# A change to a kernel

A Trainium2 kernel in raw Bass for eight cores. Each change is traced through the code before it is run; then its result is given, and at the end why.

## The inputs

From the reference program:

~~~python
kernel_name = 'mk_sandwich_d1_jaxref_1024_2e4949'
def setup_inputs(seed: int = 0):
    np.random.seed(seed)
    _w = jnp.asarray
    def _L0_attn_setup():
        import jax, jax.numpy as jnp
        import numpy as np
        HID, H, B, T = (1024, 16, 4, 2048)
        D = HID // H
        BETA_MIN, BETA_MAX, EPS = (0.8, 0.999, 1e-06)
        def _rope_cache(T, D):
            inv_freq = 1.0 / 10000.0 ** (jnp.arange(0, D, 2, dtype=jnp.float32) / D)
            t = jnp.arange(T, dtype=jnp.float32)
            freqs = t[:, None] * inv_freq[None, :]
            emb = jnp.concatenate([freqs, freqs], axis=-1)
            return (jnp.cos(emb)[None, :, None, :], jnp.sin(emb)[None, :, None, :])
        def _apply_rope(u, cos, sin):
            u1, u2 = jnp.split(u, 2, axis=-1)
            rot = jnp.concatenate([-u2, u1], axis=-1)
            return u * cos + rot * sin
        def _phi(u):
            return jax.nn.elu(u) + 1.0
        key = jax.random.key(seed)
        ks = jax.random.split(key, 8)
        s = 1.0 / np.sqrt(HID)
        x = jax.random.normal(ks[0], (B, T, HID), dtype=jnp.float32)
        Wq = jax.random.normal(ks[1], (HID, HID), dtype=jnp.float32) * s
        Wk = jax.random.normal(ks[2], (HID, HID), dtype=jnp.float32) * s
        Wv = jax.random.normal(ks[3], (HID, HID), dtype=jnp.float32) * s
        Wb = jax.random.normal(ks[4], (H, HID), dtype=jnp.float32) * s
        bb = jnp.full((H,), float(np.log(0.95 / 0.05)), dtype=jnp.float32)
        Wo = jax.random.normal(ks[5], (HID, HID), dtype=jnp.float32) * s
        bo = jnp.zeros((HID,), dtype=jnp.float32)
        scale = jnp.ones((HID,), dtype=jnp.float32)
        return {'x': x, 'Wq': Wq, 'Wk': Wk, 'Wv': Wv, 'Wb': Wb, 'bb': bb, 'Wo': Wo, 'bo': bo, 'scale': scale}
    _L0_attn_in = _L0_attn_setup()
    def _L0_ffn_setup():
        import jax, jax.numpy as jnp
        import numpy as np
        DIM = 1024
        HIDDEN = 3072
        SCALE = 1.0 / 127.0
        def _dequant(w_int, dtype):
            return w_int.astype(dtype) * jnp.asarray(SCALE, dtype)
        key = jax.random.key(seed)
        k_x, k_g, k_u, k_d = jax.random.split(key, 4)
        x = jax.random.normal(k_x, (4, 2048, DIM), dtype=jnp.float32)
        w_gate = jax.random.randint(k_g, (HIDDEN, DIM), -127, 128, dtype=jnp.int32)
        w_up = jax.random.randint(k_u, (HIDDEN, DIM), -127, 128, dtype=jnp.int32)
        w_down = jax.random.randint(k_d, (DIM, HIDDEN), -127, 128, dtype=jnp.int32)
        return {'x': x, 'w_gate': w_gate, 'w_up': w_up, 'w_down': w_down}
    _L0_ffn_in = _L0_ffn_setup()
    _d = {
        "L0_attn_x": _L0_attn_in["x"],
        "L0_attn_Wq": _L0_attn_in["Wq"],
        "L0_attn_Wk": _L0_attn_in["Wk"],
        "L0_attn_Wv": _L0_attn_in["Wv"],
        "L0_attn_Wb": _L0_attn_in["Wb"],
        "L0_attn_bb": _L0_attn_in["bb"],
        "L0_attn_Wo": _L0_attn_in["Wo"],
        "L0_attn_bo": _L0_attn_in["bo"],
        "L0_attn_scale": _L0_attn_in["scale"],
        "L0_ffn_w_gate": _L0_ffn_in["w_gate"],
        "L0_ffn_w_up": _L0_ffn_in["w_up"],
        "L0_ffn_w_down": _L0_ffn_in["w_down"],
    }
    _x0 = _d["L0_attn_x"]
    _d["L0_attn_x"] = jax.random.normal(jax.random.fold_in(jax.random.key(seed), 1), (32, 2048, 1024), dtype=_x0.dtype)
    del _x0
    return _d
~~~

## The kernel

This version passes the check below. Parts that the changes do not touch are left out, as marked.

~~~python
import math
import numpy as np
from contextlib import ExitStack
import concourse.bass as bass
import concourse.mybir as mybir
F32 = mybir.dt.float32
BF16 = mybir.dt.bfloat16
F32R = mybir.dt.float32r
I8 = mybir.dt.int8
AF = mybir.ActivationFunctionType
ALU = mybir.AluOpType
AX = mybir.AxisListType
H, D = 16, 64
# ... lines 14 to 20 left out
SPLIT = 128
FIRST, LAST = 8320, 229375
def build_core_program(n_seq=4, tiles_per_seq=4):
# ... lines 24 to 55 left out
    def sem(name):
        return ctx.enter_context(nc.semaphore(name))
    def sems(name, n):
        return [sem(f"{name}{i}") for i in range(n)]
    HM = sbt("hm", [128, 12288])
    XN1 = sbt("xn1T", [128, 2, 8, TILE], F32R)
    XN2T = sbt("xn2T", [128, 2, 8, TILE], BF16)
    QB = sbt("qb", [128, 4, HID])
    KB = sbt("kb", [128, 4, HID])
    VB = sbt("vb", [128, 4, HID])
# ... lines 66 to 79 left out
    utri_r = sbt("utri_s", [128, 128], F32R)
    iden = sbt("iden_s", [128, 128])
    wbt = sbt("wbt", [128, 8, 2, 16], F32R)
    bbt = sbt("bbt", [16, 1])
    bt_ln = sbt("bt_ln", [128, 4, 16])
    bt_P = sbt("bt_P", [128, 4, 16])
    bt_Pi = sbt("bt_Pi", [128, 4, 16])
    bt_PC = sbt("bt_PC", [128, 4, 16])
    den_s = sbt("den_s", [128, 16])
    cpool = sbt("cpool", [128, 8])
    st1 = sbt("st1", [128, 2, 3, 4])
    s1 = sbt("s1", [128, 4, 4])
    sN = sbt("sN", [128, 9, 4])
    c3s = sbt("c3s", [128, 2, 4])
    s4 = sbt("s4", [128, 6, 4])
    ps = ctx.enter_context(nc.psum_tensor("ps", [128, 8, 512], F32))
    utri = utri_r[:].bitcast(F32)
    ones = utri[:, 127:128].broadcast_to([128, 128])
    c_lneps = cpool[:, 0:1]
    c_rmseps = cpool[:, 1:2]
    c_mhalf = cpool[:, 2:3]
    c_mone = cpool[:, 3:4]
    c_invh = cpool[:, 4:5]
    c_s127 = cpool[:, 5:6]
    c_minvh = cpool[:, 6:7]
    const_ld, ln_ld, wb_ld = sem("const_ld"), sem("ln_ld"), sem("wb_ld")
    cs_ld, sc_ld = sem("cs_ld"), sem("sc_ld")
    gu_st, dn_st = sem("gu_st"), sem("dn_st")
    ring_ld = sems("ring_ld", 4)
    xn_ld, xa_ld, x1_st, x1_ld, o_st = (
        sems("xn_ld", 4), sems("xa_ld", 4), sems("x1_st", 4), sems("x1_ld", 4), sems("o_st", 4))
    z_add = sem("z_add")
    x2T_ld = sem("x2T_ld")
    p_ring, p_qkv, p_cum = sem("p_ring"), sem("p_qkv"), sem("p_cum")
    p_kT, p_dS, p_kcz, p_qT, p_sc, p_av = (
        sem("p_kT"), sem("p_dS"), sem("p_kcz"), sem("p_qT"), sem("p_sc"), sem("p_av"))
    p_x1T, p_beta, p_g, p_wo, p_f = (
# ... lines 117 to 123 stand in the diff
        sem("a_n"), sem("a_x2"), sem("a_sil"), sem("a_f"), sem("a_ln4"))
    v_set, v_wb, v_ln1, v_x1, v_beta = (
        sem("v_set"), sem("v_wb"), sem("v_ln1"), sem("v_x1"), sem("v_beta"))
    v_Pi, v_rq, v_rk, v_s0 = sem("v_Pi"), sem("v_rq"), sem("v_rk"), sem("v_s0")
    v_den, v_mask, v_av, v_st = sem("v_den"), sem("v_mask"), sem("v_av"), sem("v_st")
    v_h, v_n, v_x2, v_hm, v_f, v_ln4 = (
        sem("v_h"), sem("v_n"), sem("v_x2"), sem("v_hm"), sem("v_f"), sem("v_ln4"))
    NSET = 9
    NCONST = 3
    def four(ap):
        return ap.rearrange("p (j n) -> p j n", j=4)
    def banks2(b):
        return ps[:, b:b + 2, :].rearrange("p b n -> p (b n)")
    def heads(buf):
        return buf[:].rearrange("p c (h e) -> p c h e", e=D)
    HMb = HM[:].bitcast(BF16).rearrange("p (m u n) -> p m u n", u=2, n=TILE)
    QHL = QB[:].rearrange("p c f -> p (c f)").bitcast(BF16).rearrange(
        "p (c u f) -> p c u f", c=4, u=2)
    JUNK = HM[:, 11264:12288].bitcast(BF16).rearrange("p (i n) -> p i n", i=2)
    JUNKN = AT[:].rearrange("p h n -> p (h n)").bitcast(BF16).rearrange("p (i n) -> p i n", i=4)
    COS = HM[:, 8192:8320].rearrange("p (c e) -> p c e", c=4)
    SIN = HM[:, 8320:8448].rearrange("p (c e) -> p c e", c=4)
    scale_f = SIL[:].rearrange("p i n -> p (i n)")
    RAW = RING[:].rearrange("p s n -> p (s n)").bitcast(F32).rearrange(
        "p (s k n) -> p s k n", s=4, k=2)
    WGU = RING[:].rearrange("p s (w k n) -> p s w k n", w=2, k=8)
    WD = RING[:].rearrange("p s (r n) -> p s r n", r=2)
    qv, kv = heads(QB), heads(KB)
    xch = xd.rearrange("(t c p) f -> t c p f", c=4, p=128)
    och = outd.rearrange("(t c p) f -> t c p f", c=4, p=128)
    def g_base(t):
        return 32 + 68 * t if t >= 0 else 0
    def g_qkv(t, j, kg):
        return g_base(t) + 4 * j + kg
    def g_gu(t, m):
        return g_base(t) + (24 if t + 1 < NT else 0) + m
    def g_wo(t, half, kg):
        return g_base(t) + (48 if t >= 0 else 24) + 4 * half + kg
# ... lines 162 to 198 left out
                    load(g_dn(t, i), wdb_d[i])
    def gpsimd_program(eng):
        def load_xn(n):
            for c in range(4):
                if n >= 3:
                    eng.wait_ge(o_st[c], (n - 2) * DMA)
                elif n == 2:
                    eng.wait_ge(x1_st[c], DMA)
                    eng.wait_ge(v_n, 14 + c + 1)
                    eng.wait_ge(a_n, 12 + c + 1)
                elif n == 1:
                    eng.wait_ge(p_x1T, 2 * c + 2)
                eng.dma_start(out=XS[:, c, :], in_=xch[n, c]).then_inc(xn_ld[c], DMA)
        def store_x1(t):
            for c in range(4):
                eng.wait_ge(v_n, 18 * t + 7 + c + 1)
                eng.dma_start(out=x1_d[t % 2, c], in_=XS[:, c, :]).then_inc(x1_st[c], DMA)
        def load_x1(t, last):
            for c in range(4):
                if last:
                    eng.wait_ge(o_st[c], t * DMA)
                else:
                    eng.wait_ge(x1_st[c], (t + 2) * DMA)
                    eng.wait_ge(v_n, 18 * (t + 1) + 14 + c + 1)
                    eng.wait_ge(a_n, 18 * (t + 1) + 12 + c + 1)
                eng.dma_start(out=XS[:, c, :], in_=x1_d[t % 2, c]).then_inc(x1_ld[c], DMA)
        def store_out(t):
            for c in range(4):
                eng.wait_ge(v_ln4, 9 * t + 5 + c + 1)
                eng.dma_start(out=och[t, c], in_=XS[:, c, :]).then_inc(o_st[c], DMA)
        def add_z(a, c):
            if a % TPS == 0 and c == 0:
                return
            eng.wait_ge(v_den, 28 * a + 7 * c)
            eng.wait_ge(p_kT, 8 * a + 2 * c + 2)
            eng.wait_ge(p_dS, 8 * a + 2 * c + 2)
            eng.dma_start(out=KB[0:1, c, :], in_=RS[127:128, :], accum_op=ALU.add
# ... lines 236 to 242 stand in the diff
            eng.dma_start(out=COS, in_=cos_d[:, ti:ti + 4, :]).then_inc(cs_ld, DMA)
            eng.dma_start(out=SIN, in_=sin_d[:, ti:ti + 4, :]).then_inc(cs_ld, DMA)
        def load_scale(a):
            if a:
                eng.wait_ge(v_hm, 72 * a)
            eng.dma_start(out=scale_f, in_=sc_d[:, :]).then_inc(sc_ld, DMA)
        def load_xa(a):
            for c in range(4):
                if a + 1 < NT:
                    eng.wait_ge(p_x1T, 8 * (a + 1) + 2 * c + 2)
                else:
                    eng.wait_ge(o_st[c], (a - 1) * DMA)
                eng.dma_start(out=XS[:, c, :], in_=xch[a, c]).then_inc(xa_ld[c], DMA)
        def cast_gu(part):
            for m in range(6 * part, 6 * part + 6):
                eng.dma_start(out=wgub_d[m], in_=wgu_d[m]).then_inc(gu_st, DMA)
        def cast_dn(part):
            for i in range(3 * part, 3 * part + 3):
                eng.dma_start(out=wdb_d[i], in_=wd_d[i]).then_inc(dn_st, DMA)
        load_xn(0)
        load_cs(0)
        load_xn(1)
        eng.wait_ge(v_w, 16)
        cast_gu(0)
        for t in range(-1, NT):
            if t >= 0:
                store_x1(t)
            if t >= 1:
                load_x1(t - 1, False)
            if t >= 0 and t + 1 < NT:
                load_cs(t + 1)
            if t >= 1:
                store_out(t - 1)
            if t >= 0 and t + 2 < NT:
                load_xn(t + 2)
            if t + 1 < NT:
                for c in range(4):
# ... lines 280 to 292 left out
    def tensor_program(eng):
        def ring_wait(g):
            eng.wait_ge(ring_ld[g % 4], (g // 4 + 1) * DMA)
        def transposes(src, b0, done):
            for half in range(2):
                for j in range(4):
                    f = half * 4 + j
                    tr = eng.transpose(ps[:, b0 + half, j * 128:(j + 1) * 128],
                                       src[:, f * 128:(f + 1) * 128], iden[:])
                tr.then_inc(done, 1)
# ... lines 303 to 318 left out
        def qkv_bank_free(a, j, c):
            if j:
                prev = [a_q, a_q, a_k, a_k, a_v][j - 1]
# ... lines 322 to 334 left out
            eng.wait_ge(a_beta, 3 * a + 3)
            if a == 1:
                eng.wait_ge(v_h, 12)
            if a >= 2:
                eng.wait_ge(a_f, 4 * (a - 2) + 3)
            bl = bt_ln[:].rearrange("p c h -> p (c h)")
            eng.matmul(ps[:, 4, 0:64], utri, bl, start=True, stop=True)
            eng.matmul(ps[:, 4, 64:128], ones, bl, start=True, stop=True).then_inc(p_cum, 1)
        def gate_up(t, m):
            g, b = g_gu(t, m), 4 + 2 * (m % 2)
            ring_wait(g)
            if m == 0:
                eng.wait_ge(x2T_ld, 8 * (t + 1) * DMA)
                if t == 0:
                    eng.wait_ge(v_h, 12)
                else:
                    eng.wait_ge(a_f, 4 * t)
                    eng.wait_ge(v_f, 4 * t)
                if t + 1 < NT:
                    eng.wait_ge(a_P, 2 * (t + 1) + 2)
            if m >= 2:
                eng.wait_ge(a_sil, 24 * t + m - 1)
            for k in range(8):
                for u in range(2):
                    mm = eng.matmul(ps[:, b, :], WGU[:, g % 4, 0, k, :], XN2T[:, u, k, :],
                                    start=(k + u == 0), stop=(k == 7 and u == 1))
            mm.then_inc(p_g, 1)
            if m >= 2:
                eng.wait_ge(v_hm, 72 * t + 3 * (m - 2) + 1)
            for k in range(8):
                for u in range(2):
                    mm = eng.matmul(ps[:, b + 1, :], WGU[:, g % 4, 1, k, :], XN2T[:, u, k, :],
                                    start=(k + u == 0), stop=(k == 7 and u == 1))
            mm.then_inc(p_ring, 1)
        def kT(a, c):
            if c:
                eng.wait_ge(v_mask, 8 * a + 2 * (c - 1) + 1)
# ... lines 372 to 378 stand in the diff
            b0 = 2 if c else 0
            for h in range(16):
                rows = slice(64 * (h % 2), 64 * (h % 2) + 64)
                mm = eng.matmul(ps[rows, b0, (h // 2) * 64:(h // 2 + 1) * 64],
                                KB[:, c, h * 64:(h + 1) * 64], VB[:, c, h * 64:(h + 1) * 64],
                                start=True, stop=True, tile_position=(0, 64 * (h % 2)))
                if h >= 14:
                    mm.then_inc(p_dS, 1)
        def kcz(a, c):
            eng.wait_ge(a_kT, 8 * a + 2 * c + 2)
            eng.wait_ge(v_ks, 4 * a + c + 1)
            for hh in range(2):
                eng.matmul(ps[:, 2 + hh, :], utri_r[:], KHL32[:, 0, hh * 512:(hh + 1) * 512],
                           start=True, stop=False)
                eng.matmul(ps[:, 2 + hh, :], utri_r[:], KHL32[:, 1, hh * 512:(hh + 1) * 512],
                           start=False, stop=True).then_inc(p_kcz, 1)
        def qT(a, c):
            eng.wait_ge(v_den, 28 * a + 7 * c + 6)
            if c == 0:
                eng.wait_ge(a_dS, 8 * a + 2)
            else:
                eng.wait_ge(v_av, 8 * a + 2 * c)
                if a + 1 < NT:
                    eng.wait_ge(v_x1, 8 * (a + 1) + 2 * c)
            transposes(QB[:, c, :], 0, p_qT)
        def scores(a, c):
            eng.wait_ge(a_kT, 8 * a + 2 * c + 2)
            eng.wait_ge(a_qT, 8 * a + 2 * c + 2)
            if c < 3:
                eng.wait_ge(a_dS, 8 * a + 2 * c + 4)
            else:
                eng.wait_ge(v_den, 28 * a + 28)
            for j in range(8):
                for r in range(2):
                    rows = slice(64 * r, 64 * r + 64)
                    mm = eng.matmul(ps[:, 2 - 2 * r + j // 4, (j % 4) * 128:(j % 4 + 1) * 128],
                                    KF[rows, j, :], QF[rows, j, :], start=True, stop=True)
                    if j == 7:
                        mm.then_inc(p_sc, 1)
        def av(a, c):
# ... lines 419 to 425 left out
            for j in range(8):
                b, sl = j // 4, slice((j % 4) * 128, (j % 4 + 1) * 128)
                eng.matmul(ps[:, b, sl], S2[:, j, :], QF[:, j, :], start=(j % 4 == 0), stop=False,
                           skip_group_check=True)
            for j in range(8):
                b, sl = j // 4, slice((j % 4) * 128, (j % 4 + 1) * 128)
# ... lines 432 to 484 left out
        def wo(a):
            for half in range(2):
                for kg in range(4):
                    i = 24 + 4 * half + kg
                    eng.wait_ge(v_w, 32 * a + i + 1)
                    for c in range(4):
                        if kg == 0:
                            wo_bank_free(a, half, c)
                        for kk in range(2):
                            for u in range(2):
                                mm = eng.matmul(ps[:, 4 * half + c, :],
# ... lines 496 to 502 left out
        def wo_bank_free(a, half, c):
            t = a - 1
            if half == 0:
# ... lines 506 to 512 left out
            elif t < 0:
                if c == 0:
                    eng.wait_ge(a_P, 2 * a + 2)
# ... lines 516 to 519 left out
        def down_block(t, c, mk, g):
            for half in range(2):
                for u in range(2):
                    mm = eng.matmul(ps[:, 2 * c + half, :], HMb[:, mk, u, c * 128:(c + 1) * 128],
                                    WD[:, g % 4, mk % 2, half * 512:(half + 1) * 512],
# ... lines 525 to 581 left out
    def scalar_program(eng):
        def square(junk, src, dst):
            return eng.activation(junk, src, AF.Square, accum_out=dst)
        def weights_1(a, i):
# ... lines 586 to 593 left out
            eng.activation(w_slot(i)[:, 0], RAW[:, g % 4], AF.Identity, scale=float(SPLIT - 1)
# ... lines 595 to 605 left out
        def ln1_rstd(n):
            eng.wait_ge(v_ln1, 8 * n + 3)
            eng.activation(s1[:, 3, :], s1[:, 2, :], AF.Ln, bias=c_lneps, scale=c_minvh
                           ).then_inc(a_ln1, 1)
            eng.wait_ge(a_ln1, 10 * n + 9)
            eng.activation(st1[:, n % 2, 1, :], s1[:, 3, :], AF.Exp, scale=c_mhalf
                           ).then_inc(a_ln1, 1)
        def x1_1(n, c):
            if n >= 1 and c == 0:
                eng.wait_ge(p_ring, g_w(n - 1, 23) + 1)
            for half in range(2):
                eng.wait_ge(p_x1T, 8 * n + 2 * c + half + 1)
                eng.activation(XN1[:, 0, half * 4:half * 4 + 4, c * 128:(c + 1) * 128],
                               four(ps[:, x1_bank(n, c) + half, :]), AF.Identity,
                               scale=float(1.0 / SPLIT)).then_inc(a_x1, 1)
# ... lines 621 to 633 left out
        def beta_logits(n):
            eng.wait_ge(p_beta, 2 * n + 1)
            if n:
                eng.wait_ge(v_den, 28 * n)
            else:
                eng.wait_ge(v_wb, 2)
                eng.wait_ge(v_set, NSET)
            eng.activation(RS[0:16, 0:512], ps[0:16, 2, :], AF.Identity, bias=bbt[:, :]
                           ).then_inc(a_beta, 1)
        def beta(n):
            bl = bt_ln[:].rearrange("p c h -> p (c h)")
            eng.wait_ge(p_beta, 2 * n + 2)
            if n:
                eng.wait_ge(p_cum, n)
            eng.activation(bl, ps[:, 3, 0:64], AF.Exp, scale=c_mone).then_inc(a_beta, 1)
            eng.wait_ge(v_beta, 3 * n + 3)
            eng.activation(bl, bl, AF.Ln).then_inc(a_beta, 1)
        def evict(a, j):
            buf = [QB, KB, VB][j // 2]
            done = [a_q, a_k, a_v][j // 2]
            if j == 0 and a:
                eng.wait_ge(x2T_ld, 8 * a * DMA)
            if j == 4 and a >= 2:
                eng.wait_ge(v_ln4, 9 * (a - 1))
            for c in range(4):
                if c < 3:
                    eng.wait_ge(p_qkv, 18 * a + 3 * j + c + 1)
                else:
                    eng.wait_ge(p_ring, g_qkv(a - 1, j, 3) + 1)
                eng.activation(buf[:, c, (j % 2) * 512:(j % 2 + 1) * 512], ps[:, c, :],
                               AF.Identity).then_inc(done, 1)
        def decay(a):
            eng.wait_ge(p_cum, a + 1)
            if a:
                eng.wait_ge(v_den, 28 * a)
                eng.wait_ge(v_st, 16 * a)
            eng.activation(bt_P[:].rearrange("p c h -> p (c h)"), ps[:, 4, 0:64], AF.Exp
# ... lines 671 to 684 stand in the diff
                eng.activation(KF[:, half * 4:half * 4 + 4, :], four(ps[:, 2 + half, :]),
                               AF.Identity).then_inc(a_kT, 1)
        def keys_hi(a, c):
            if a or c:
                eng.wait_ge(z_add, z_count(a, c) * DMA)
            if c:
                eng.wait_ge(p_av, 8 * a + 2 * c)
            eng.activation(KHL32[:, 0, :], KB[:, c, :], AF.Identity).then_inc(a_ks, 1)
        def qT_evict(a, c):
            for half in range(2):
                eng.wait_ge(p_qT, 8 * a + 2 * c + half + 1)
                eng.activation(QF[:, half * 4:half * 4 + 4, :], four(ps[:, half, :]),
                               AF.Identity).then_inc(a_qT, 1)
        def dS_evict(a, c):
            b0 = 2 if c else 0
            eng.wait_ge(p_dS, 8 * a + 2 * c + 2)
            if c >= 2:
                eng.wait_ge(v_st, 16 * a + 4 * (c - 1))
            elif a:
                eng.wait_ge(v_st, 16 * a - 4 + 4 * c)
            eng.activation(DS[:, c % 2, :, :].rearrange("p j e -> p (j e)"), ps[:, b0, :],
                           AF.Identity).then_inc(a_dS, 2)
        def av_hi(a, c):
            for b in range(2):
                eng.wait_ge(p_av, 8 * a + 2 * c + b + 1)
                eng.activation(QBr[:, c, 4 * b:4 * b + 4, :], four(ps[:, b, :]), AF.Identity,
                               scale=float(1.0 / SPLIT)).then_inc(a_av, 1)
        def attention_slice(a, m):
            c = m // 5
            if m % 5 == 0 and c:
                av_hi(a, c - 1)
            if m % 5 == 0 and c < 4:
                if c == 0:
                    dS_evict(a, 0)
                kT_evict(a, c)
            if m % 5 == 1 and c < 4:
                keys_hi(a, c)
# ... lines 722 to 736 left out
        def silu(t, m):
# ... lines 738 to 741 left out
            eng.activation(SIL[:, m % 2, :], ps[:, 4 + 2 * (m % 2), :], AF.Silu, scale=c_s127
# ... lines 743 to 759 left out
        def ln4_rstd(t):
            eng.wait_ge(v_ln4, 9 * t + 3)
            eng.activation(s4[:, 4, :], s4[:, 3, :], AF.Ln, bias=c_lneps, scale=c_minvh
                           ).then_inc(a_ln4, 1)
            eng.wait_ge(a_ln4, 10 * t + 5)
            eng.activation(s4[:, 4, :], s4[:, 4, :], AF.Exp, scale=c_mhalf).then_inc(a_ln4, 1)
        def ln4_scale(t, c):
            if c == 0:
                eng.wait_ge(v_ln4, 9 * t + 5)
            eng.activation(VB[:, c, :], VB[:, c, :], AF.Identity, bias=s4[:, 5, c:c + 1],
                           scale=s4[:, 4, c:c + 1]).then_inc(a_ln4, 1)
        def norms(a):
            n, v = 18 * a, 18 * a
            for c in range(4):
                eng.wait_ge(v_h, 12 * a + 8 + c + 1)
                square(JUNKN[:, c, :], KB[:, c, :], sN[:, 0, c:c + 1]).then_inc(a_n, 1)
            eng.wait_ge(a_n, n + 4)
            eng.activation(sN[:, 1, :], sN[:, 0, :], AF.Ln, bias=c_rmseps, scale=c_invh
                           ).then_inc(a_n, 1)
            eng.wait_ge(a_n, n + 5)
            eng.activation(sN[:, 1, :], sN[:, 1, :], AF.Exp, scale=c_mhalf).then_inc(a_n, 1)
            for c in range(4):
                eng.wait_ge(v_n, v + c + 1)
                square(JUNKN[:, c, :], KB[:, c, :], sN[:, 3, c:c + 1]).then_inc(a_n, 1)
            eng.wait_ge(v_n, v + 6)
            eng.activation(sN[:, 5, :], sN[:, 4, :], AF.Ln, bias=c_lneps, scale=c_minvh
                           ).then_inc(a_n, 1)
            eng.wait_ge(a_n, n + 11)
            eng.activation(sN[:, 5, :], sN[:, 5, :], AF.Exp, scale=c_mhalf).then_inc(a_n, 1)
            for c in range(4):
                eng.wait_ge(v_n, v + 7 + c + 1)
                square(JUNKN[:, c, :], XS[:, c, :], sN[:, 3, c:c + 1]).then_inc(a_n, 1)
            eng.wait_ge(v_n, v + 14)
            eng.activation(sN[:, 8, :], sN[:, 4, :], AF.Ln, bias=c_lneps, scale=c_minvh
                           ).then_inc(a_n, 1)
            eng.wait_ge(a_n, n + 17)
            eng.activation(sN[:, 8, :], sN[:, 8, :], AF.Exp, scale=c_mhalf).then_inc(a_n, 1)
        def project(a):
            t = a - 2
            for i in range(24):
                if 1 <= i < 23:
                    weights_1(a, i + 1)
                if t >= 0:
                    if i == 0:
                        for c in range(3):
                            ln4_square(t, c)
                    if i == 1:
                        ln4_square(t, 3)
                    if i == 2:
                        ln4_rstd(t)
# ... lines 810 to 825 stand in the diff
                      ).then_inc(wb_ld, DMA)
        for dst, src in [(bbt[:, :], bb_d[:, :]), (RS[:, 128:256], u_d[:, :]),
                         (iden[:], id_d[:, :])]:
            eng.dma_start(out=dst, in_=src).then_inc(const_ld, DMA)
        eng.dma_start(out=bo_f[:], in_=bof_d[:, :]).then_inc(ln_ld, DMA)
        eng.wait_ge(v_set, NSET)
        for c in range(4):
            ln1_sums(0, c)
        ln1_rstd(0)
        for c in range(4):
            x1_1(0, c)
        beta_logits(0)
        beta(0)
        for i in range(2):
            weights_1(0, i)
        for t in range(-1, NT):
            a, n = t + 1, t + 2
            if t >= 1:
                f_evict(t - 1)
            if a < NT:
                project(a)
            elif t >= 1:
                for c in range(4):
                    ln4_square(t - 1, c)
                ln4_rstd(t - 1)
                for c in range(4):
                    ln4_scale(t - 1, c)
            for m in range(24):
                if t >= 0:
                    silu(t, m)
                if a < NT:
                    attention_slice(a, m)
                    if m in (21, 22):
                        weights_1(a, m + 3)
                if n < NT:
                    front_slice(n, m)
            if a < NT:
# ... lines 863 to 876 left out
    def vector_program(eng):
        def nvar(out, total, sq, done, n):
            eng.scalar_tensor_tensor(out, total, 1.0 / HID, total, ALU.mult, ALU.mult
                                     ).then_inc(done, 1)
            eng.wait_ge(done, n + 1)
            eng.tensor_tensor(out, out, sq, ALU.subtract).then_inc(done, 1)
        def ln1_stats(n):
            eng.wait_ge(a_ln1, 10 * n + 8)
            eng.tensor_scalar(st1[:, n % 2, 0, :], s1[:, 0, :], 1.0 / HID, None, ALU.mult
                              ).then_inc(v_ln1, 1)
            nvar(s1[:, 2, :], s1[:, 0, :], s1[:, 1, :], v_ln1, 8 * n + 1)
            eng.wait_ge(a_ln1, 10 * n + 10)
            eng.scalar_tensor_tensor(st1[:, n % 2, 2, :], st1[:, n % 2, 0, :], -1.0,
                                     st1[:, n % 2, 1, :], ALU.mult, ALU.mult).then_inc(v_ln1, 1)
        def weights_2(a, i):
            g = g_w(a, i)
            eng.wait_ge(a_w, 32 * a + i + 1)
            eng.scalar_tensor_tensor(w_slot(i)[:, 1], RAW[:, g % 4], float(SPLIT),
                                     w_slot(i)[:, 0], ALU.mult, ALU.subtract).then_inc(v_w, 1)
        def ln1_apply(n, c):
            eng.tensor_scalar(XS[:, c, :], XS[:, c, :], st1[:, n % 2, 0, c:c + 1],
                              st1[:, n % 2, 1, c:c + 1], ALU.subtract, ALU.mult
                              ).then_inc(v_ln1, 1)
        def x1_2(n, c):
            for half in range(2):
                sl = slice(half * 4, half * 4 + 4)
                eng.wait_ge(a_x1, 8 * n + 2 * c + half + 1)
                eng.scalar_tensor_tensor(XN1[:, 1, sl, c * 128:(c + 1) * 128],
                                         XN1[:, 0, sl, c * 128:(c + 1) * 128], float(1 - SPLIT),
                                         four(ps[:, x1_bank(n, c) + half, :]), ALU.mult, ALU.add
                                         ).then_inc(v_x1, 1)
        def x2_lo(a):
            for c in range(4):
                eng.wait_ge(a_x2, 4 * a + c + 1)
                eng.tensor_tensor(QHL[:, c, 1, :], KB[:, c, :], QHL[:, c, 0, :], ALU.subtract
                                  ).then_inc(v_x2, 1)
        def beta(n):
            eng.wait_ge(a_beta, 3 * n + 2)
            eng.tensor_scalar(bt_ln[:], bt_ln[:], 1.0, None, ALU.add).then_inc(v_beta, 1)
            eng.wait_ge(v_beta, 3 * n + 1)
            eng.reciprocal(bt_ln[:], bt_ln[:]).then_inc(v_beta, 1)
            eng.wait_ge(v_beta, 3 * n + 2)
            eng.tensor_scalar(bt_ln[:], bt_ln[:], 0.8, 0.999, ALU.max, ALU.min
# ... lines 920 to 932 stand in the diff
                if i < 2:
# ... lines 934 to 940 stand in the diff
                        eng.wait_ge(p_ring, g_dn(a - 2, 11) + 1)
                eng.tensor_tensor(sa, lo, cosb, ALU.mult).then_inc(done, 1)
            if step == 1:
                eng.tensor_tensor(sb, lo, sinb, ALU.mult).then_inc(done, 1)
            if step == 2:
                eng.wait_ge(done, n + 2)
                eng.tensor_tensor(lo, hi, sinb, ALU.mult).then_inc(done, 1)
            if step == 3:
                eng.wait_ge(done, n + 3)
                eng.tensor_tensor(hi, hi, cosb, ALU.mult).then_inc(done, 1)
            if step == 4:
                eng.tensor_tensor(lo, sa, lo, ALU.subtract).then_inc(done, 1)
# ... lines 953 to 961 stand in the diff
            sm = HM[:, s0 + 2048:s0 + 4096].rearrange("p (c h e) -> p c h e", c=4, e=D)
            eng.wait_ge(a_phi, 4 * a + i + 1)
            eng.scalar_tensor_tensor(buf[:, :, hs, :], buf[:, :, hs, :], 0.0, sm, ALU.max,
# ... lines 965 to 971 stand in the diff
                              ALU.mult).then_inc(v_rk, 1)
        def inverse_decay(a):
            eng.wait_ge(a_P, 2 * a + 1)
            eng.reciprocal(bt_Pi[:].rearrange("p c h -> p (c h)"),
                           bt_P[:].rearrange("p c h -> p (c h)")).then_inc(v_Pi, 1)
        def zero_state(a):
            if a % TPS == 0:
                if a:
                    eng.wait_ge(v_st, 16 * a)
                eng.memset(S2[:, :, :], 0.0).then_inc(v_s0, 1)
        def keys_lo(a, c):
            eng.wait_ge(a_ks, 4 * a + c + 1)
            eng.tensor_tensor(KHL32[:, 1, :], KB[:, c, :], KHL32[:, 0, :], ALU.subtract
                              ).then_inc(v_ks, 1)
# ... lines 986 to 992 stand in the diff
                                  QB[:, c, hh * 512:(hh + 1) * 512], ps[:, 2 + hh, :], ALU.mult
                                  ).then_inc(v_den, 1)
            eng.wait_ge(v_den, n + 2)
            eng.tensor_reduce(den_s[:, :], RS[:].rearrange("p (h e) -> p h e", e=D), AX.X, ALU.add
                              ).then_inc(v_den, 1)
            eng.wait_ge(v_den, n + 3)
            eng.scalar_tensor_tensor(den_s[:, :], bt_Pi[:, c, :], float(EPS), den_s[:, :],
                                     ALU.mult, ALU.add).then_inc(v_den, 1)
            eng.wait_ge(v_den, n + 4)
            eng.reciprocal(den_s[:, :], den_s[:, :]).then_inc(v_den, 1)
            eng.wait_ge(v_den, n + 5)
            eng.tensor_tensor(qv[:, c], qv[:, c],
                              den_s[:].unsqueeze(2).broadcast_to([128, H, D]), ALU.mult
                              ).then_inc(v_den, 1)
            eng.tensor_tensor(RS[96:128, :].rearrange("p (h e) -> p h e", e=D),
                              banks2(2)[96:128].rearrange("p (h e) -> p h e", e=D),
                              bt_P[96:128, c, :].unsqueeze(2).broadcast_to([32, H, D]), ALU.mult
                              ).then_inc(v_den, 1)
        def mask(a, c):
            for r in range(2):
                eng.wait_ge(p_sc, 8 * a + 2 * c + r + 1)
                eng.tensor_tensor(AT[:, 8 * r:8 * r + 8, :],
                                  banks2(2 - 2 * r).rearrange("p (h n) -> p h n", n=128),
                                  utri.unsqueeze(1).broadcast_to([128, 8, 128]), ALU.mult
                                  ).then_inc(v_mask, 1)
        def av_lo(a, c):
            for b in range(2):
                sl = slice(4 * b, 4 * b + 4)
                eng.wait_ge(p_av, 8 * a + 2 * c + 2)
                eng.wait_ge(a_av, 8 * a + 2 * c + b + 1)
                eng.scalar_tensor_tensor(VBr[:, c, sl, :], QBr[:, c, sl, :], float(1 - SPLIT),
                                         four(ps[:, b, :]), ALU.mult, ALU.add).then_inc(v_av, 1)
        def state(a, c):
            n = 16 * a + 4 * c
            eng.wait_ge(a_dS, 8 * a + 2 * c + 2)
            eng.wait_ge(p_av, 8 * a + 2 * c + 2)
            if c == 0:
                eng.wait_ge(v_s0, a // TPS + 1)
                eng.wait_ge(a_P, 2 * a + 2)
            pce = bt_PC[:, c, :].rearrange("p (j two) -> p j two", two=2)
            for r in range(2):
                rows, cols = slice(64 * r, 64 * r + 64), slice(64 * r, 64 * r + 64)
                eng.tensor_tensor(DS[rows, c % 2], DS[rows, c % 2], S2[rows, :, cols], ALU.add
                                  ).then_inc(v_st, 1)
            for r in range(2):
                rows, cols = slice(64 * r, 64 * r + 64), slice(64 * r, 64 * r + 64)
# ... lines 1039 to 1100 left out
        def ln4_out(t, c):
            eng.wait_ge(a_ln4, 10 * t + 6 + c + 1)
            eng.wait_ge(x1_ld[c], (t + 1) * DMA)
            eng.tensor_tensor(XS[:, c, :], VB[:, c, :], XS[:, c, :], ALU.add).then_inc(v_ln4, 1)
# ... lines 1105 to 1116 left out
        def add_output(a, half, c):
            hs = slice(half * 512, (half + 1) * 512)
            if half == 0:
                eng.wait_ge(v_h, 12 * a + c + 1)
            if c < 3:
                eng.wait_ge(p_wo, 6 * a + 3 * half + c + 1)
            else:
                eng.wait_ge(p_ring, g_w(a, 27 + 4 * half) + 1)
            eng.scalar_tensor_tensor(KB[:, c, hs], ps[:, 4 * half + c, :],
                                     st1[:, a % 2, 2, c:c + 1], KB[:, c, hs],
# ... lines 1127 to 1148 left out
            nvar(sN[:, 4, :], sN[:, 2, :], sN[:, 3, :], v_n, n + 4)
            eng.wait_ge(a_n, n + 12)
            eng.scalar_tensor_tensor(c3s[:, a % 2, :], sN[:, 2, :], 1.0 / HID, sN[:, 5, :],
                                     ALU.mult, ALU.mult).then_inc(v_n, 1)
            for c in range(4):
                eng.scalar_tensor_tensor(XS[:, c, :], KB[:, c, :], sN[:, 5, c:c + 1], XS[:, c, :],
                                         ALU.mult, ALU.add, accum_out=sN[:, 6, c:c + 1]
                                         ).then_inc(v_n, 1)
            eng.wait_ge(v_n, n + 11)
            eng.tensor_scalar(sN[:, 7, :], sN[:, 6, :], 1.0 / HID, None, ALU.mult
                              ).then_inc(v_n, 1)
            eng.wait_ge(a_n, n + 16)
            nvar(sN[:, 4, :], sN[:, 6, :], sN[:, 3, :], v_n, n + 12)
            eng.wait_ge(a_n, n + 18)
            for c in range(4):
                eng.tensor_scalar(KB[:, c, :], XS[:, c, :], sN[:, 7, c:c + 1], sN[:, 8, c:c + 1],
                                  ALU.subtract, ALU.mult).then_inc(v_n, 1)
        for i, val in enumerate([LNEPS, EPS, -0.5, -1.0, 1.0 / HID, SCALE127, -1.0 / HID]):
            eng.memset(cpool[:, i:i + 1], float(val)).then_inc(v_set, 1)
        eng.memset(cpool[:, 7:8], 0.0).then_inc(v_set, 1)
        eng.wait_ge(const_ld, NCONST * DMA)
        eng.tensor_copy(utri_r[:], RS[:, 128:256]).then_inc(v_set, 1)
        eng.wait_ge(wb_ld, DMA)
        wb32 = RS[:, 0:128].rearrange("p (k h) -> p k h", h=16)
        eng.tensor_scalar(wbt[:, :, 0, :], wb32, float(SPLIT - 1), None, ALU.mult
                          ).then_inc(v_wb, 1)
        eng.wait_ge(v_wb, 1)
        eng.scalar_tensor_tensor(wbt[:, :, 1, :], wb32, float(SPLIT), wbt[:, :, 0, :], ALU.mult,
                                 ALU.subtract).then_inc(v_wb, 1)
        eng.wait_ge(const_ld, NCONST * DMA)
        eng.tensor_copy(utri_r[:], RS[:, 128:256]).then_inc(v_set, 1)
        def project(a):
            t = a - 2
            for i in range(24):
                if 1 <= i < 23:
                    weights_2(a, i + 1)
                if t >= 0 and i == 1:
# ... lines 1186 to 1214 stand in the diff
            ln1_apply(0, c)
        for c in range(4):
            x1_2(0, c)
        beta(0)
        for i in range(2):
            weights_2(0, i)
        for t in range(-1, NT):
            a, n = t + 1, t + 2
            if t >= 1:
                f_evict(t - 1)
            if a < NT:
                project(a)
            elif t >= 1:
                ln4_var(t - 1)
                ln4_shift(t - 1)
                for c in range(4):
                    ln4_out(t - 1, c)
            for m in range(24):
                if t >= 0:
                    hm(t, m)
                if a < NT:
                    attention_slice(a, m)
                    if m in (21, 22):
                        weights_2(a, m + 3)
                if n < NT:
                    front_slice(n, m)
            if a < NT:
                residual(a)
                outputs(a)
                norms(a)
                x2_lo(a)
            if n < NT:
                for i in range(2):
                    weights_2(n, i)
        f_evict(NT - 1)
        ln4_var(NT - 1)
        ln4_shift(NT - 1)
        for c in range(4):
            ln4_out(NT - 1, c)
# ... lines 1254 to 1261 left out
def prep_weights(Wq, Wk, Wv, Wb, bb, Wo, bo, scale, w_gate, w_up, w_down):
# ... lines 1263 to 1266 left out
    out = {
# ... lines 1268 to 1273 left out
        "lnscale": np.ascontiguousarray(
            np.broadcast_to(scale.reshape(1, HID), (128, HID))),
# ... lines 1276 to 1288 left out
    inv = 1.0 / 10000.0 ** (np.arange(0, D, 2, dtype=np.float64) / D)
# ... lines 1290 to 1324 left out
~~~

## The check

Each version is built for the chip and then run in the instruction-level simulator with its race detector on. The run must end, and the outputs must be finite and agree with the reference within bounds. A version can fail by a data race, a semaphore race, a deadlock, NaN or inf, wrong values, a read of memory that it has not written, or a refusal by the build. The simulator fills memory that was never written with NaN and refuses most reads of bytes that still belong to an earlier tile.

## Change 1, to the kernel above

~~~diff
--- before.py
+++ after.py
@@ -117,7 +117,8 @@
         sem("p_x1T"), sem("p_beta"), sem("p_g"), sem("p_wo"), sem("p_f"))
     a_w, v_w = sem("a_w"), sem("v_w")
     a_ln1, a_x1, a_beta = sem("a_ln1"), sem("a_x1"), sem("a_beta")
-    a_q, a_k, a_v, a_P, a_phi = sem("a_q"), sem("a_k"), sem("a_v"), sem("a_P"), sem("a_phi")
+    a_q, a_k, a_v, a_P = sem("a_q"), sem("a_k"), sem("a_v"), sem("a_P")
+    a_neg, a_phi = sem("a_neg"), sem("a_phi")
     a_kT, a_dS, a_qT, a_av = sem("a_kT"), sem("a_dS"), sem("a_qT"), sem("a_av")
     a_ks, v_ks = sem("a_ks"), sem("v_ks")
     a_n, a_x2, a_sil, a_f, a_ln4 = (
@@ -236,7 +237,7 @@
                           ).then_inc(z_add, DMA)
         def load_cs(a):
             if a == 1:
-                eng.wait_ge(v_rk, 18)
+                eng.wait_ge(v_rk, 16)
             if a >= 2:
                 eng.wait_ge(p_ring, g_dn(a - 2, 11) + 1)
             ti = (a % TPS) * 4
@@ -372,7 +373,7 @@
             transposes(KB[:, c, :], 2, p_kT)
         def dS(a, c):
             if c == 0:
-                eng.wait_ge(v_rk, 18 * a + 18)
+                eng.wait_ge(v_rk, 16 * a + 16)
                 eng.wait_ge(a_v, 8 * a + 8)
             else:
                 eng.wait_ge(v_den, 28 * a + 7 * (c - 1) + 7)
@@ -671,14 +672,21 @@
                            ).then_inc(a_P, 1)
             eng.activation(bt_PC[:].rearrange("p c h -> p (c h)"), ps[:, 4, 64:128], AF.Exp
                            ).then_inc(a_P, 1)
-        def phi_exp(a, i):
+        def phi_neg(a, i):
             half = i % 2
             if i < 2:
-                eng.wait_ge(v_rq, 16 * a + 8 * half + 7)
+                eng.wait_ge(v_rq, 14 * a + 6 * half + 6)
             else:
-                eng.wait_ge(v_rk, 18 * a + 7 * half + 7)
+                eng.wait_ge(v_rk, 16 * a + 6 * half + 6)
+            hs = slice(8 * half, 8 * half + 8)
+            sm = HM[:, half * 4096 + 2048:half * 4096 + 4096].rearrange(
+                "p (c h e) -> p c h e", c=4, e=D)
+            eng.activation(sm, (qv if i < 2 else kv)[:, :, hs, :], AF.Relu, scale=c_mone
+                           ).then_inc(a_neg, 1)
+        def phi_exp(a, i):
+            eng.wait_ge(a_neg, 4 * a + i + 1)
             sm = HM[:, (i % 2) * 4096 + 2048:(i % 2) * 4096 + 4096]
-            eng.activation(sm, sm, AF.Exp).then_inc(a_phi, 1)
+            eng.activation(sm, sm, AF.Exp, scale=c_mone).then_inc(a_phi, 1)
         def kT_evict(a, c):
             for half in range(2):
                 eng.wait_ge(p_kT, 8 * a + 2 * c + half + 1)
@@ -810,16 +818,13 @@
                     if i in (4, 5):
                         ln4_scale(t, 2 * i - 8)
                         ln4_scale(t, 2 * i - 7)
-                if i == 8:
-                    phi_exp(a, 0)
                 if i == 12:
                     decay(a)
-                if i == 14:
-                    phi_exp(a, 1)
-                if i == 18:
-                    phi_exp(a, 2)
-                if i == 22:
-                    phi_exp(a, 3)
+                for half, first in [(0, 8), (1, 13), (2, 16), (3, 20)]:
+                    if i == first:
+                        phi_neg(a, half)
+                    if i == first + 1:
+                        phi_exp(a, half)
                 if i % 4 == 3:
                     evict(a, i // 4)
         eng.dma_start(out=RS[:, 0:128], in_=wb_d[:, :, :].rearrange("p k h -> p (k h)")
@@ -920,13 +925,12 @@
                               ).then_inc(v_beta, 1)
         def rope(a, i, step):
             buf, done = (qv, v_rq) if i < 2 else (kv, v_rk)
-            n = 16 * a + 8 * i if i < 2 else 18 * a + 7 * (i - 2)
+            n = 14 * a + 6 * i if i < 2 else 16 * a + 6 * (i - 2)
             hs = slice(8 * (i % 2), 8 * (i % 2) + 8)
             lo, hi = buf[:, :, hs, 0:32], buf[:, :, hs, 32:64]
             s0 = (i % 2) * 4096
             sa = HM[:, s0:s0 + 1024].rearrange("p (c h e) -> p c h e", c=4, e=32)
             sb = HM[:, s0 + 1024:s0 + 2048].rearrange("p (c h e) -> p c h e", c=4, e=32)
-            sm = HM[:, s0 + 2048:s0 + 4096].rearrange("p (c h e) -> p c h e", c=4, e=D)
             cosb = COS.unsqueeze(2).broadcast_to([128, 4, 8, 32])
             sinb = SIN.unsqueeze(2).broadcast_to([128, 4, 8, 32])
             if step == 0:
@@ -934,7 +938,7 @@
                     eng.wait_ge(a_q, 8 * a + 4 * i + 4)
                 else:
                     eng.wait_ge(a_k, 8 * a + 4 * (i - 2) + 4)
-                    eng.wait_ge(v_rq, 16 * a + 8 * (i - 2) + 8)
+                    eng.wait_ge(v_rq, 14 * a + 11 + i)
                 if i == 0:
                     eng.wait_ge(cs_ld, 2 * (a + 1) * DMA)
                     if a >= 2:
@@ -953,9 +957,6 @@
             if step == 5:
                 eng.wait_ge(done, n + 4)
                 eng.tensor_tensor(hi, hi, sb, ALU.add).then_inc(done, 1)
-            if step == 6:
-                eng.wait_ge(done, n + 6)
-                eng.tensor_scalar(sm, buf[:, :, hs, :], 0.0, None, ALU.min).then_inc(done, 1)
         def phi_sum(a, i, buf, done):
             hs = slice(8 * (i % 2), 8 * (i % 2) + 8)
             s0 = (i % 2) * 4096
@@ -965,7 +966,7 @@
                                      ALU.add).then_inc(done, 1)
         def k_scale(a, i):
             hs = slice(8 * (i % 2), 8 * (i % 2) + 8)
-            eng.wait_ge(v_rk, 18 * a + 2 * i + 11)
+            eng.wait_ge(v_rk, 16 * a + 2 * i + 9)
             eng.wait_ge(v_Pi, a + 1)
             eng.tensor_tensor(kv[:, :, hs, :], kv[:, :, hs, :],
                               bt_Pi[:, :, hs].unsqueeze(3).broadcast_to([128, 4, 8, D]),
@@ -986,7 +987,7 @@
         def den(a, c):
             n = 28 * a + 7 * c
             if c == 0:
-                eng.wait_ge(v_rq, 16 * a + 16)
+                eng.wait_ge(v_rq, 14 * a + 14)
             for hh in range(2):
                 eng.wait_ge(p_kcz, 8 * a + 2 * c + hh + 1)
                 eng.tensor_tensor(RS[:, hh * 512:(hh + 1) * 512],
@@ -1186,29 +1187,26 @@
                     ln4_var(t)
                 if t >= 0 and i == 3:
                     ln4_shift(t)
-                for half, first in [(0, 4), (1, 10), (2, 14), (3, 18)]:
-                    for step in range(7):
+                for half, first in [(0, 4), (1, 9), (2, 13), (3, 17)]:
+                    for step in range(6):
                         if i == first + step // 2:
                             rope(a, half, step)
-                if t >= 0 and i == 7:
-                    ln4_out(t, 0)
-                if t >= 0 and i == 8:
-                    ln4_out(t, 1)
-                    ln4_out(t, 2)
-                if i == 9:
+                if t >= 0 and i in (7, 8):
+                    ln4_out(t, 2 * i - 14)
+                    ln4_out(t, 2 * i - 13)
+                if i == 12:
                     phi_sum(a, 0, qv, v_rq)
-                    if t >= 0:
-                        ln4_out(t, 3)
-                if i == 13:
+                if i == 16:
                     inverse_decay(a)
-                if i == 17:
                     phi_sum(a, 1, qv, v_rq)
+                if i == 20:
+                    phi_sum(a, 2, kv, v_rk)
                 if i == 21:
-                    phi_sum(a, 2, kv, v_rk)
+                    k_scale(a, 2)
                 if i == 22:
-                    k_scale(a, 2)
-            phi_sum(a, 3, kv, v_rk)
-            k_scale(a, 3)
+                    phi_sum(a, 3, kv, v_rk)
+                if i == 23:
+                    k_scale(a, 3)
             zero_state(a)
         ln1_stats(0)
         for c in range(4):
~~~

### Trace

1. Hunks, in order.
- Semaphores: `a_neg` is added beside `a_phi`.
- `load_cs`, `dS`: the `v_rk` thresholds go from 18 to 16 per tile.
- `phi_neg` (ScalarE) is new: it reads `qv`/`kv` and writes the `sm` part of HM. `phi_exp` now waits on `a_neg` and uses `scale=c_mone`.
- Scalar `project`: neg/exp pairs at i = 8/9, 13/14, 16/17 and 20/21.
- `rope`: bases 14a+6i and 16a+6(i-2); step 0 of i≥2 waits `14 * a + 11 + i`; step 6 (VectorE min) is gone.
- `k_scale` waits 16a+2i+9; `den` waits 14a+14.
- Vector `project`: ropes at 4, 9, 13, 17; `phi_sum` at 12, 16, 20, 22; `k_scale` at 21, 23; `inverse_decay` at 16; `ln4_out` two per step at 7 and 8.

2. Arithmetic of the new path. Relu(-x) is max(-x,0), and Exp with scale -1 gives exp(min(x,0)), which is what step 6 plus Exp gave. `phi_sum` then forms max(x,0) plus that. Shapes: `qv[:, :, hs, :]` is [128,4,8,64]; `sm` is 2048 words viewed as 4×8×64. `phi_exp` walks the same 2048 words flat. The operands are fp32 SBUF on ScalarE, and `c_mone` is a [128,1] pointer scale already used by `beta`. The Trainium skill's ScalarE page says relu is filler in every table set, so Exp and Relu share one. The scalar program passes `eng.wait_ge(v_set, NSET)` before any of it, so `c_mone` is written.

3. `v_rq` by hand. The vector queue emits rope(0) at i=4..6 (counts 1..6), rope(1) at 9..11 (7..12), `phi_sum(0)` at 12 (13) and `phi_sum(1)` at 16 (14). Base for rope(1) at a=0: 6. Its step 2 waits 8, step 3 waits 9 and step 5 waits 10; these are its own steps 1, 2 and 3. rope(2) waits 0+11+2=13 and rope(3) waits 14: both already issued before them. For a=1 everything shifts by 14, and `den` waits 28, the tile's total. The last tile differs only by its multiple of 14.

4. `v_rk` by hand. rope(2) at 13..15 gives 1..6, rope(3) at 17..19 gives 7..12, `phi_sum(2)` at 20 gives 13, `k_scale(2)` at 21 waits 4+9=13 and gives 14, `phi_sum(3)` at 22 gives 15, and `k_scale(3)` at 23 waits 15 and gives 16. `dS` and `load_cs(1)` wait 16. No threshold exceeds its supply, and each names the intended increment.

5. Is `phi_neg` ordered after rope? Waits: i=0 14a+6, i=1 14a+12, i=2 16a+6, i=3 16a+12. Each equals the sixth increment of its rope, so both `lo` and `hi` are finished. Removing step 6 took away `wait_ge(done, n + 6)`; this same value is now waited for on ScalarE. `phi_sum` gets its rope data through `a_phi`, which follows `a_neg`, which follows this wait.

6. Can `phi_neg` overwrite `sm` while an earlier reader is active? Previously the first writer was VectorE itself; now it is another engine.
- phi_neg(2) against `phi_sum(0)`, both words 2048:4096: rope(2) step 0 first passes `eng.wait_ge(v_rq, 14 * a + 11 + i)` = 14a+13, and phi_neg(2) needs all six of rope(2).
- phi_neg(3) against `phi_sum(1)`: rope(3) waited 14a+14.
- phi_neg(0) of a=1 against `phi_sum(2)` of a=0: `k_scale(2)` waited v_rk 13 on the vector queue before rope(0) of a=1 could run. phi_neg(1) against `phi_sum(3)`: `k_scale(3)` waited 15.

7. For a≥2, HM held the FFN's HMb, read by TensorE. rope(0) step 0 waits `p_ring, g_dn(a - 2, 11) + 1`, and phi_neg(0) waits for rope(0)'s last step, so the down reads are over. rope(1), although earlier in the schedule, still follows that wait on its queue. `hm(a-1, ...)` comes after the whole vector `project`, hence after `phi_sum(3)` and its `a_phi` wait. `sm` ends at 4096 and 8192; COS starts at 8192 and JUNK at 11264, so there is no overlap.

8. Same-engine pair on ScalarE: `phi_exp` reads what `phi_neg` wrote. The second waits `a_neg, 4 * a + i + 1`; the four increments per tile run in order i=0..3 and `phi_exp` uses the same index. Writers of the source: `phi_sum` overwrites `buf` only after `a_phi`, so phi_neg's read is done. evict(1), at i=7, writes columns 512:1024, while phi_neg(0) reads heads 0..7, columns 0:512.

9. Could the new queue orders deadlock? Scalar needs: neg0 at 8 needs vector step 6; neg1 at 13 needs 11; neg2 at 16 needs 15; neg3 at 20 needs 19. Vector needs: rope1 at 9 needs evict 1 (scalar 7); `phi_sum(0)` at 12 needs exp0 (9); rope2 at 13 needs evict 2 (11); step 16 needs decay (12) and exp1 (14); rope3 at 17 needs evict 3 (15); `phi_sum(2)` at 20 needs exp2 (17); `phi_sum(3)` at 22 needs exp3 (21). Every arrow points to an earlier step number.

10. With the weights: evict(j) at scalar step 4j+3 needs weight 4j+3, made by `weights_2` at vector step 4j+2, ahead of that step's ropes. For evict 3 (scalar 15) the vector must reach 14, needing evict 2 and exp0, both earlier. For evict 4 (19) it must reach 18, needing exp1, decay and evict 3. For evict 5 (23) it must reach 22, needing exp2 at 17. No cycle closes. The slot waits inside `weights_1` are left out, but weight i+1 at scalar step i can only look back at older consumed weights.

11. Moved `ln4_out`: c=0,1 at step 7, c=2,3 at step 8, in the same order, so the 9t+5+c+1 thresholds in `store_out` hold. It needs `ln4_scale`, at scalar steps 4 and 5, and `x1_ld`, whose gpsimd loads wait on the previous tile's norms; nothing from steps 7 to 9. The end value 9t+9 still meets evict j=4's `9 * (a - 1)` with t=a-2.

12. `inverse_decay` moves from 13 to 16. Its reader `k_scale(2)` at 21 waits `v_Pi, a + 1`, already supplied. Its write of `bt_Pi` follows `den(a-1)`, since `decay(a)` waits `v_den, 28 * a` ahead of the a_P increment that `inverse_decay` waits for. It needs a_P 2a+1 from scalar step 12.

13. Weighing. No fault was found. The riskiest new access is ScalarE's write of `sm` in words that VectorE's `phi_sum` and TensorE's down product read before; rope step 0's waits on `14 * a + 11 + i` and on `p_ring`, carried by phi_neg's wait for the sixth rope increment, close it. What remains open is a `v_rq` or `v_rk` threshold on an unprinted line. The forecast is that the version should pass.

Verdict before the run: it passes the check (chance of passing: 92 in 100).

### Result

The version passed the check. It also gave the right result on a Trainium2 chip.

## Why change 1 passed

A near version deadlocked:

~~~text
DeadlockException: Deadlock detected!
simulate(): machine quiescent with 5 timeline(s) still parked — deadlock:
  Core 0: DVE waits for an instruction of its own.
  Core 0: DVE is stuck at I-38503 (EventSemaphore, just before kernel.py:951): v_rq (Sem175) is 8 and must be >= 9. DVE I-38504 (TensorTensor, kernel.py:951) would add 1, but comes 1 instruction after this wait, on the same engine; 215 more instructions would add to it.
[cut]
~~~

From that version to this one:

~~~diff
--- before.py
+++ after.py
@@ -676,5 +676,5 @@
             half = i % 2
             if i < 2:
-                eng.wait_ge(v_rq, 14 * a + 7 * half + 6)
+                eng.wait_ge(v_rq, 14 * a + 6 * half + 6)
             else:
                 eng.wait_ge(v_rk, 16 * a + 6 * half + 6)
@@ -926,5 +926,5 @@
         def rope(a, i, step):
             buf, done = (qv, v_rq) if i < 2 else (kv, v_rk)
-            n = 14 * a + 7 * i if i < 2 else 16 * a + 6 * (i - 2)
+            n = 14 * a + 6 * i if i < 2 else 16 * a + 6 * (i - 2)
             hs = slice(8 * (i % 2), 8 * (i % 2) + 8)
             lo, hi = buf[:, :, hs, 0:32], buf[:, :, hs, 32:64]
@@ -939,5 +939,5 @@
                 else:
                     eng.wait_ge(a_k, 8 * a + 4 * (i - 2) + 4)
-                    eng.wait_ge(v_rq, 14 * a + 7 * (i - 2) + 7)
+                    eng.wait_ge(v_rq, 14 * a + 11 + i)
                 if i == 0:
                     eng.wait_ge(cs_ld, 2 * (a + 1) * DMA)
~~~

The most fragile place is the base of `rope`. `v_rq` is one counter, so each threshold must count the increments that VectorE has issued ahead of it. The order is rope(0) at 4 to 6, rope(1) at 9 to 11, then `phi_sum(a, 0, qv, v_rq)` at 12: six, six, then one. With `n = 14 * a + 6 * i`, rope(1) of tile 0 starts from 6 and step 2's `eng.wait_ge(done, n + 2)` asks for 8, its own first two increments.

The near version used `14 * a + 7 * i`, as if `phi_sum(0)` came before rope(1). Step 2 then asked for 9 while 6 + 2 = 8 had been issued, and the ninth increment was step 2's own `eng.tensor_tensor(lo, hi, sinb, ALU.mult)` just behind the wait. The message shows exactly that: 8, needed 9, next instruction on the same engine. This rule comes from the code and the message.

The other two lines carry the same count. The near version's step-0 wait gave rope(2) 7, met by rope(1)'s first increment; 13 includes `phi_sum(0)`, which reads the `sm` words that phi_neg(2) later overwrites. With 7, the order of VectorE's queue would put `phi_sum(0)` ahead of rope(2)'s increments; whether the race detector accepts that was not run. The near version's `phi_neg` value for half 1 of tile 0 was 13, merely later than the 12 needed.

The trace in hindsight. The forecast was right. Step 3 decided it: it listed the increments in issue order and got 6 as rope(1)'s base, with waits 8, 9 and 10 met by its own steps 1, 2 and 3. Step 6 covers the other real risk, the reuse of `sm`, through 13 and 14. Step 10 rested partly on left-out lines, the slot waits of `weights_1`, and step 13 left open an unprinted `v_rq` or `v_rk` threshold; the pass settles both as far as the check goes, and the chip run agreed.

To carry over. When instructions that increment a shared semaphore are dropped or reordered, list its increments in the engine's new issue order and recompute every base and threshold from that list, including whether a wait asks for an increment issued behind it on the same engine.
